# A change to a kernel

A Trainium2 kernel in Tile for eight cores. Each change is traced through the code before it is run; then its result is given, and at the end why.

## The reference

~~~python
import numpy as np
import jax
import jax.numpy as jnp
def _softmax(x, axis=-1):
    return jax.nn.softmax(x, axis=axis)
def _gelu(x):
    return jax.nn.gelu(x, approximate=True)
def _silu(x):
    return jax.nn.silu(x)
def _sigmoid(x):
    return jax.nn.sigmoid(x)
def _layernorm(x, axis=-1, eps=1e-05):
    m = jnp.mean(x, axis=axis, keepdims=True)
    v = jnp.var(x, axis=axis, keepdims=True)
    return (x - m) / jnp.sqrt(v + eps)
def _scatter_add(tgt, idx, src, axis=0):
    return tgt.at[idx].add(src)
def _segment_sum(src, seg, n):
    return jax.ops.segment_sum(src, seg, n)
kernel_name = 'mk_prb_d1_jaxref_r4_ad87c6'
def setup_float32(seed: int=0):
    np.random.seed(seed)
    _w = jnp.asarray
    def _L0_attn_setup():
        import jax, jax.numpy as jnp
        import numpy as np
        N_EMBD = 256
        N_HEAD = 8
        HEAD_DIM = N_EMBD // N_HEAD
        EPS = 1e-06
        def _lrpe(xh, theta, n):
            idx = jnp.arange(n, dtype=xh.dtype).reshape(1, n, 1)
            th = theta * idx
            th = th[None]
            return jnp.concatenate([xh * jnp.cos(th), xh * jnp.sin(th)], axis=-1)
        def _srmsnorm(y):
            ms = jnp.mean(jnp.square(y), axis=-1, keepdims=True)
            return y * jax.lax.rsqrt(ms + EPS)
        key = jax.random.key(0)
        ks = jax.random.split(key, 8)
        b, n = (2, 512)
        x = jax.random.normal(ks[0], (b, n, N_EMBD), dtype=jnp.float32)
        slope_rate = -jax.random.uniform(ks[1], (N_HEAD, 1, 1), dtype=jnp.float32)
        s = 0.02
        qkvu_w = jax.random.normal(ks[2], (4 * N_EMBD, N_EMBD), dtype=jnp.float32) * s
        qkvu_b = jnp.zeros((4 * N_EMBD,), dtype=jnp.float32)
        out_w = jax.random.normal(ks[3], (N_EMBD, N_EMBD), dtype=jnp.float32) * s
        out_b = jnp.zeros((N_EMBD,), dtype=jnp.float32)
        d = N_EMBD
        theta = (10000.0 ** (-2.0 / d * jnp.arange(d, dtype=jnp.float32))).reshape(N_HEAD, 1, HEAD_DIM)
        return {'x': x, 'slope_rate': slope_rate, 'qkvu_w': qkvu_w, 'qkvu_b': qkvu_b, 'out_w': out_w, 'out_b': out_b, 'theta': theta}
    _L0_attn_in = _L0_attn_setup()
    def _L0_ffn_setup():
        import jax, jax.numpy as jnp
        import numpy as np
        B, S, H, F, E = (2, 512, 256, 1024, 8)
        key = jax.random.key(0)
        ks = jax.random.split(key, 4)
        x = jax.random.normal(ks[0], (B, S, H), dtype=jnp.float32)
        w_router = jax.random.normal(ks[1], (H, E), dtype=jnp.float32) * 0.02
        w1 = jax.random.normal(ks[2], (E, H, F), dtype=jnp.float32) * 0.02
        b1 = jnp.zeros((E, F), dtype=jnp.float32)
        w2 = jax.random.normal(ks[3], (E, F, H), dtype=jnp.float32) * 0.02
        b2 = jnp.zeros((E, H), dtype=jnp.float32)
        return {'x': x, 'w_router': w_router, 'w1': w1, 'b1': b1, 'w2': w2, 'b2': b2}
    _L0_ffn_in = _L0_ffn_setup()
    _d = {'L0_attn_x': _L0_attn_in['x'], 'L0_attn_slope_rate': _L0_attn_in['slope_rate'], 'L0_attn_qkvu_w': _L0_attn_in['qkvu_w'], 'L0_attn_qkvu_b': _L0_attn_in['qkvu_b'], 'L0_attn_out_w': _L0_attn_in['out_w'], 'L0_attn_out_b': _L0_attn_in['out_b'], 'L0_attn_theta': _L0_attn_in['theta'], 'L0_ffn_w_router': _L0_ffn_in['w_router'], 'L0_ffn_w1': _L0_ffn_in['w1'], 'L0_ffn_b1': _L0_ffn_in['b1'], 'L0_ffn_w2': _L0_ffn_in['w2'], 'L0_ffn_b2': _L0_ffn_in['b2']}
    _x0 = _d['L0_attn_x']
    _d['L0_attn_x'] = jax.random.normal(jax.random.fold_in(jax.random.key(0), 1), (2, 2048, 256), dtype=_x0.dtype)
    del _x0
    return _d
def reference_float32(L0_attn_x, L0_attn_slope_rate, L0_attn_qkvu_w, L0_attn_qkvu_b, L0_attn_out_w, L0_attn_out_b, L0_attn_theta, L0_ffn_w_router, L0_ffn_w1, L0_ffn_b1, L0_ffn_w2, L0_ffn_b2):
    def _L0_attn_ref(x, slope_rate, qkvu_w, qkvu_b, out_w, out_b, theta):
        import jax, jax.numpy as jnp
        import numpy as np
        N_EMBD = 256
        N_HEAD = 8
        HEAD_DIM = N_EMBD // N_HEAD
        EPS = 1e-06
        def _lrpe(xh, theta, n):
            idx = jnp.arange(n, dtype=xh.dtype).reshape(1, n, 1)
            th = theta * idx
            th = th[None]
            return jnp.concatenate([xh * jnp.cos(th), xh * jnp.sin(th)], axis=-1)
        def _srmsnorm(y):
            ms = jnp.mean(jnp.square(y), axis=-1, keepdims=True)
            return y * jax.lax.rsqrt(ms + EPS)
        b, n, hd = x.shape
        h = N_HEAD
        qkvu = x @ qkvu_w.T + qkvu_b
        q, k, v, u = jnp.split(qkvu, 4, axis=-1)
        def to_heads(t):
            return t.reshape(b, n, h, hd // h).transpose(0, 2, 1, 3)
        q, k, v = (to_heads(q), to_heads(k), to_heads(v))
        q = jax.nn.silu(q)
        k = jax.nn.silu(k)
        q = _lrpe(q, theta, n)
        k = _lrpe(k, theta, n)
        tril = jnp.tril(jnp.ones((n, n), dtype=x.dtype))
        mask = jnp.exp(slope_rate * tril)
        energy = jnp.einsum('bhne,bhme->bhnm', q, k) * mask[None]
        out = jnp.einsum('bhnm,bhmd->bhnd', energy, v)
        out = out.transpose(0, 2, 1, 3).reshape(b, n, hd)
        out = _srmsnorm(out)
        out = u * out
        out = out @ out_w.T + out_b
        return out
    def _L0_ffn_ref(x, w_router, w1, b1, w2, b2):
        import jax, jax.numpy as jnp
        import numpy as np
        B, S, H, F, E = (2, 512, 256, 1024, 8)
        Bs, Ss, Hs = x.shape
        n_experts = w1.shape[0]
        logits = jnp.einsum('bsh,he->bse', x, w_router)
        probs = jax.nn.softmax(logits, axis=-1)
        sel = jnp.argmax(probs, axis=-1)
        wgt = jnp.take_along_axis(probs, sel[..., None], axis=-1)[..., 0]
        xt = x.reshape(-1, Hs)
        sel_t = sel.reshape(-1)
        wgt_t = wgt.reshape(-1)
        out = jnp.zeros_like(xt)
        for e in range(n_experts):
            h = jax.nn.relu(xt @ w1[e] + b1[e])
            y = h @ w2[e] + b2[e]
            m = (sel_t == e).astype(xt.dtype) * wgt_t
            out = out + m[:, None] * y
        return out.reshape(Bs, Ss, Hs)
    x = L0_attn_x
    xn = _layernorm(x, axis=-1)
    x = x + _L0_attn_ref(xn, L0_attn_slope_rate, L0_attn_qkvu_w, L0_attn_qkvu_b, L0_attn_out_w, L0_attn_out_b, L0_attn_theta) + _L0_ffn_ref(xn, L0_ffn_w_router, L0_ffn_w1, L0_ffn_b1, L0_ffn_w2, L0_ffn_b2)
    return x
_drawn_inputs = setup_float32
def setup_float32(seed=0):
    import zlib
    import numpy as np
    out = dict(_drawn_inputs(seed))
    spreads = {'L0_attn_qkvu_b': (0.0, 0.1),
     'L0_attn_out_b': (0.0, 0.1),
     'L0_ffn_b1': (0.0, 0.8),
     'L0_ffn_b2': (0.0, 0.41)}
    factors = {'L0_attn_slope_rate': 4.681}
    for name, (base, spread) in spreads.items():
        noise = np.random.default_rng([zlib.crc32(name.encode()), seed]).standard_normal(out[name].shape)
        drawn = base * np.exp(spread * noise) if base else spread * noise
        out[name] = jnp.asarray(drawn.astype(out[name].dtype))
    for name, factor in factors.items():
        out[name] = (out[name] * factor).astype(out[name].dtype)
    return out
def setup_inputs():
    return {k: jnp.asarray(v).astype(jnp.bfloat16) for k, v in setup_float32(0).items()}
def reference(**inputs):
    out = reference_float32(**{k: v.astype(jnp.float32) for k, v in inputs.items()})
    return jax.tree.map(lambda v: v.astype(jnp.bfloat16), out)
~~~

## The kernel

This version passes the check below. Parts that the changes do not touch are left out, as marked.

~~~python
import contextlib
import numpy as np
import ml_dtypes
from concourse import bass, mybir
from concourse.libnrt import CoreAddress, get_dma_mask_from_physical, logical_to_physical_core_id
ACT = mybir.ActivationFunctionType
ALU = mybir.AluOpType
AX = mybir.AxisListType
F32 = mybir.dt.float32
BF16 = mybir.dt.bfloat16
F16 = mybir.dt.float16
I32 = mybir.dt.int32
GROUPS = [list(range(8))]
TWO_PI = 6.283185
HALF_PI = 1.5707963
MAGIC = 12582912.0
CAP = 96
CP = CAP + 2
NP = 512 + CAP
def input_shard_spec():
    return {"L0_attn_x": ("core_a", ("core_b", "hbm"), None)}
def _consts():
# ... lines 23 to 40 left out
    cf = np.zeros((8, 128, 17), np.float32)
# ... lines 42 to 47 left out
def kernel(tc, ins, outs):
# ... lines 49 to 60 left out
    ):
        def bank(dtype=F32, cols=512, name="bank"):
            return ps.tile([128, cols], dtype, name=name, tag="bank")
        with tc.manual_schedule(
            engines={mybir.EngineType.PE, mybir.EngineType.Activation, mybir.EngineType.DVE, mybir.EngineType.Pool}
        ):
            posi = cst.tile([128, 512], F32, name="posi")
            nc.gpsimd.iota(posi[:], [[1, 512]], base=0, channel_multiplier=0, allow_small_or_imprecise_dtypes=True)
            warm = cst.tile([128, 512], BF16, name="warm")
            nc.vector.memset(warm[:], 0.0)
            epsb = cst.tile([128, 1], F32, name="epsb")
            nc.vector.memset(epsb[:], 1e-5)
            hpi = cst.tile([128, 1], F32, name="hpi")
            nc.vector.memset(hpi[:], HALF_PI)
            x_sb = cst.tile([128, 4, 256], BF16, name="x_sb")
            nc.sync.dma_start(out=x_sb[:], in_=x[0].rearrange("(i p) c -> p i c", p=128))
            pida = nc.scalar.partition_id()
            cf = cst.tile([128, 17], F32, name="cf")
            nc.scalar.dma_start(out=cf[:], in_=cf_d[bass.ds(pida * 128, 128), :])
            theta = cst.tile([128, 2], BF16, name="theta")
# ... lines 81 to 85 left out
            cb = cst.tile([128, 640], BF16, name="cb")
            nc.sync.dma_start(out=cb[:], in_=cb_d[:, :])
            wq = cst.tile([128, 8, 256], BF16, name="wq")
            wq_src = ins["L0_attn_qkvu_w"].rearrange("(j p) c -> p j c", p=128)
            nc.sync.dma_start(out=wq[:, 2:6], in_=wq_src[:, 2:6])
            wr = cst.tile([128, 2, 8], BF16, name="wr")
            nc.sync.dma_start(out=wr[:], in_=ins["L0_ffn_w_router"].rearrange("(k p) e -> p k e", p=128))
            dummy = cst.tile([128, 1], F32, name="dummy")
            nc.scalar.activation(dummy[:], epsb[:], ACT.Sqrt)
            nc.sync.dma_start(out=wq[:, 0:2], in_=wq_src[:, 0:2])
            slope = cst.tile([128, 8], BF16, name="slope")
# ... lines 97 to 99 left out
            cs_ = cst.tile([128, 88], F32, name="cs_")
            nc.sync.dma_start(out=cs_[:], in_=cs_d[:, :])
            nc.sync.dma_start(out=wq[:, 6:8], in_=wq_src[:, 6:8])
            rows = cst.tile([88, 128], BF16, name="rows")
# ... lines 104 to 107 left out
            def stream(out, in_):
                dma = nc.sync.dma_start(out=out, in_=in_)
                if len(queued) >= 3:
                    tc.add_manual_dep(
                        dma.ins,
                        queued[-3].ins.name,
                        mybir.DependencyInfo(mybir.DependencyClass.Sync, mybir.DependencyReason.DATA),
                        reason="short DMA queue",
                    )
                queued.append(dma)
            w1 = []
            w2 = []
            wo = cst.tile([128, 2, 256], BF16, name="wo")
            bv = cst.tile([128, 256], BF16, name="bv")
            bo = cst.tile([128, 256], BF16, name="bo")
            for e in range(8):
                a = cst.tile([128, 2, 1024], BF16, name=f"w1_{e}")
# ... lines 125 to 129 left out
                b = cst.tile([128, 8, 256], BF16, name=f"w2_{e}")
# ... lines 131 to 141 left out
            iota16 = cst.tile([128, 512], F16, name="iota16")
            nc.gpsimd.iota(iota16[:], [[1, 512]], base=0, channel_multiplier=0, allow_small_or_imprecise_dtypes=True)
            mhalf = cst.tile([128, 1], F32, name="mhalf")
            nc.gpsimd.memset(mhalf[:], -0.5)
            ebase = cst.tile([128, 8], F32, name="ebase")
            nc.gpsimd.memset(ebase[:], float(np.float32(np.e)))
            S = accp.tile([128, 4, 128], F32, name="S")
            def warmup(n):
                for _ in range(n):
                    nc.tensor.matmul(
                        S[:].rearrange("p q c -> p (q c)"), warm[:, 0:128], warm[:], start=True, stop=True
                    )
            warmup(6)
            thp = cst.tile([128, 2], F32, name="thp")
            nc.gpsimd.tensor_scalar(thp[:], theta[:], float(1.0 / (2 * np.pi)), None, ALU.mult)
            thq = cst.tile([128, 2], F32, name="thq")
            nc.gpsimd.tensor_scalar(thq[:], thp[:], cf[:, 0:1], None, ALU.mult)
            us = []
            for a in range(2):
                u = cst.tile([128, 512], F32, name=f"ang_u{a}")
                nc.gpsimd.tensor_scalar(u[:], posi[:], thp[:, a : a + 1], thq[:, a : a + 1], ALU.mult, ALU.add)
                us.append(u)
            XG = cst.tile([128, 2, NP], BF16, name="XG")
            nc.gpsimd.memset(XG[:, :, 512:NP], 0.0)
            em1 = cst.tile([128, 8], F32, name="em1")
            nc.gpsimd.tensor_tensor(em1[:], ebase[:], slope[:], ALU.pow)
            nc.gpsimd.tensor_scalar(em1[:], em1[:], -1.0, None, ALU.add)
            em1x = cst.tile([128, 2, 4], F32, name="em1x")
# ... lines 170 to 175 left out
            maskE = cst.tile([128, 4, 2, 128], BF16, name="maskE")
            def head_mask(h):
                nc.gpsimd.tensor_scalar(maskE[:, h % 4, h // 4, :], tri, em1[:, h : h + 1], None, ALU.mult)
            for h in (0, 4, 1, 5):
                head_mask(h)
            YT = cst.tile([128, 2, NP], BF16, name="YT")
            base = cst.tile([128, 4, 128], BF16, name="base")
            id16 = cst.tile([128, 128], F16, name="id16")
            Sall = cst.tile([128, 8, 128], BF16, name="Sall")
# ... lines 185 to 188 left out
            st = cst.tile([128, 4, 6], F32, name="st")
            mv = cst.tile([128, 4, 2], F32, name="mv")
# ... lines 191 to 194 left out
            xT = cst.tile([128, 2, 512], BF16, name="xT")
# ... lines 196 to 203 left out
            wT = cst.tile([128, 2, 1024], BF16, name="wT")
            def weight_group(g, eng=None):
                b = bank(BF16, 512)
                for q in range(4):
                    j, k = 2 * g + q % 2, q // 2
                    nc.tensor.transpose(b[:, q * 128 : (q + 1) * 128], wq[:, j, k * 128 : (k + 1) * 128], ident)
                if eng is None:
                    return b
                eng(wT[:, :, g * 256 : (g + 1) * 256], b[:].rearrange("p (k o) -> p k o", k=2))
            warmup(1)
            wg1 = weight_group(1)
            rstd = cst.tile([128, 4], F32, name="rstd")
# ... lines 216 to 228 left out
            cols = cst.tile([128, 88], F32, name="cols")
            nc.scalar.copy(cols[:], pt[:, 0:88])
            xn = cst.tile([128, 4, 256], BF16, name="xn")
# ... lines 232 to 235 left out
            xnT = cst.tile([128, 2, 512], BF16, name="xnT")
# ... lines 237 to 243 left out
            qT = cst.tile([128, 2, 512], BF16, name="qT")
            kT = cst.tile([128, 2, 512], BF16, name="kT")
            uT = cst.tile([128, 2, 512], BF16, name="uT")
            KR = cst.tile([128, 2, 2, 512], BF16, name="KR")
            QR = cst.tile([128, 2, 2, 512], BF16, name="QR")
            sn = cst.tile([128, 2, 512], BF16, name="sn")
            cs = cst.tile([128, 2, 512], BF16, name="cs")
            V = cst.tile([128, 4, 256], BF16, name="V")
            def project(dst, j, a, func):
                b = bank()
                for k in range(2):
                    nc.tensor.matmul(
                        b[:], wT[:, k, (j + a) * 128 : (j + a + 1) * 128], xnT[:, k, :], start=k == 0, stop=k == 1
                    )
                nc.scalar.activation(dst[:, a, :], b[:], func, bias=cols[:, 64 + j + a : 65 + j + a])
            def turns(a):
                t = wrk.tile([128, 512], F32, name="ang_t", bufs=2)
                nc.vector.tensor_scalar(t[:], us[a][:], MAGIC, None, ALU.add)
                return t
            def reduced(a, t):
                f = cst.tile([128, 512], F32, name=f"ang_f{a}")
                nc.vector.scalar_tensor_tensor(f[:], t[:], MAGIC, us[a][:], ALU.subtract, ALU.subtract)
                return f
            def sincos(a, f):
                nc.scalar.activation(sn[:, a, :], f[:], ACT.Sin, scale=TWO_PI)
                g = wrk.tile([128, 512], F32, name="ang_t", bufs=2)
                nc.scalar.activation(g[:], f[:], ACT.Abs)
                nc.scalar.activation(cs[:, a, :], g[:], ACT.Sin, bias=hpi[:], scale=-TWO_PI)
            def vbank(i2):
                b = bank()
                for i in range(2):
                    for k in range(2):
                        nc.tensor.matmul(
                            b[:, i * 256 : (i + 1) * 256],
                            xnT[:, k, (2 * i2 + i) * 128 : (2 * i2 + i + 1) * 128],
                            wT[:, k, 512:768],
                            start=k == 0,
                            stop=k == 1,
                        )
                return b
            def vout(i2, b):
                nc.vector.tensor_tensor(
                    V[:, 2 * i2 : 2 * i2 + 2, :],
                    b[:].rearrange("p (i c) -> p i c", i=2),
                    bv[:].unsqueeze(1).to_broadcast([128, 2, 256]),
                    ALU.add,
                )
            def rotate(dst, src, a, s, eng=None):
                (eng or nc.vector).tensor_tensor(dst[:, a, s, :], src[:, a, :], (sn if s else cs)[:, a, :], ALU.mult)
            lgs = cst.tile([128, 8], F32, name="lgs")
            nc.vector.tensor_copy(lgs[:], lg[:, 32:40])
            L = cst.tile([128, 4, 8], F32, name="L")
# ... lines 296 to 299 left out
            mx = cst.tile([128, 4], F32, name="mx")
            nc.vector.tensor_reduce(mx[:], L[:], AX.X, ALU.max)
            eidb = cs_[:, 0:8].unsqueeze(1).to_broadcast([128, 4, 8])
            d = cst.tile([128, 4, 8], F32, name="d")
            nc.vector.tensor_tensor(d[:], L[:], mx[:].unsqueeze(2).to_broadcast([128, 4, 8]), ALU.subtract)
            eq = cst.tile([128, 4, 8], F32, name="eq")
            nc.vector.scalar_tensor_tensor(eq[:], d[:], 0.0, eidb, ALU.is_ge, ALU.mult)
            sel = cst.tile([128, 4], F32, name="sel")
            nc.vector.tensor_reduce(sel[:], eq[:], AX.X, ALU.min)
            mask = cst.tile([128, 4, 8], BF16, name="mask")
# ... lines 310 to 325 left out
            t0 = turns(0)
            cnt = cst.tile([128, 8], F32, name="cnt")
            nc.vector.tensor_copy(cnt[:], rk[:, 32:40])
            pre = cst.tile([128, 8, 8], F32, name="pre")
# ... lines 330 to 335 left out
            off = cst.tile([128, 8], F32, name="off")
            nc.vector.tensor_reduce(off[:], pre[:], AX.X, ALU.add)
            rm = cst.tile([128, 4, 8], F32, name="rm")
# ... lines 339 to 341 left out
            offi = cst.tile([128, 8], I32, name="offi")
            nc.vector.tensor_tensor(rm[:], rm[:], mask[:], ALU.mult)
            slot = cst.tile([128, 4], F32, name="slot")
            nc.vector.tensor_reduce(slot[:], rm[:], AX.X, ALU.add)
            G = cst.tile([128, 4, 512], BF16, name="G")
            for i in range(4):
                nc.vector.tensor_scalar(G[:, i, :], iota16[:], slot[:, i : i + 1], None, ALU.is_equal)
                if i == 0:
                    nc.vector.tensor_copy(offi[:], off[:])
            weight_group(2, nc.scalar.copy)
            project(qT, 0, 0, ACT.Silu)
            project(qT, 0, 1, ACT.Silu)
            v0 = vbank(0)
            v1 = vbank(1)
            f0 = reduced(0, t0)
            for k in range(2):
                b = bank()
                for i in range(4):
                    nc.tensor.matmul(b[:], xn[:, i, k * 128 : (k + 1) * 128], G[:, i, :], start=i == 0, stop=i == 3)
                (nc.scalar.copy if k else nc.vector.tensor_copy)(XG[:, k, 0:512], b[:])
            weight_group(3, nc.scalar.copy)
            t1_ = turns(1)
            f1 = reduced(1, t1_)
            sincos(0, f0)
            sincos(1, f1)
            em1p = cst.tile([128, 2], F32, name="em1p")
            nc.vector.tensor_reduce(em1p[:], em1x[:], AX.X, ALU.add)
            vout(0, v0)
            vout(1, v1)
            slot16 = cst.tile([128, 4], F16, name="slot16")
            nc.vector.tensor_copy(slot16[:], slot[:])
            negb = cst.tile([128, 64], F32, name="negb")
            nc.vector.tensor_scalar(negb[:], cols[:, 0:64], -1.0, None, ALU.mult)
            hTb = []
            for r in range(3):
                t = cst.tile([128, 8, CP], BF16, name=f"hT{r}")
                nc.vector.memset(t[:, :, CAP : CAP + 1], 0.0)
                hTb.append(t)
            for s in (1, 0):
                rotate(KR, kT, 0, s)
            XE = []
            offr = {}
            def window(e):
                offr[e] = nc.values_load(
                    offi[0:1, e : e + 1],
                    engines=[mybir.EngineType.Pool],
                    min_val=0,
                    max_val=512,
                    skip_runtime_bounds_check_because="a prefix sum of the counts of 512 tokens",
                )
                t = cst.tile([128, 2, CAP], BF16, name=f"XE{e}")
                nc.gpsimd.tensor_copy(t[:], XG[:, :, bass.ds(offr[e], CAP)])
                XE.append(t)
            def layer1(e):
                hT = hTb[e % 3]
                for g in range(2):
                    hb = bank(cols=4 * CAP)
                    for f in range(4):
                        ft = g * 4 + f
                        for k in range(2):
                            nc.tensor.matmul(
                                hb[:, f * CAP : (f + 1) * CAP],
                                w1[e][:, k, ft * 128 : (ft + 1) * 128],
                                XE[e][:, k, :],
                                start=k == 0,
                                stop=k == 1,
                            )
                    if g == 0:
                        for f in range(4):
                            nc.scalar.activation(
                                hT[:, f, 0:CAP],
                                hb[:, f * CAP : (f + 1) * CAP],
                                ACT.Relu,
                                bias=cols[:, e * 8 + f : e * 8 + f + 1],
                            )
                    else:
                        nc.vector.tensor_copy(hT[:, 4:8, CAP], cols[:, e * 8 + 4 : e * 8 + 8])
                        nc.vector.tensor_tensor(
                            hT[:, 4:8, 0:CAP],
                            hb[:].rearrange("p (f n) -> p f n", f=4),
                            negb[:, e * 8 + 4 : e * 8 + 8].unsqueeze(2).to_broadcast([128, 4, CAP]),
                            ALU.max,
                        )
            yes = []
            def layer2(e, on_act=False):
                hT = hTb[e % 3]
                yb = bank(cols=2 * CP, name="yb")
                for c in range(2):
                    for ft in range(8):
                        nc.tensor.matmul(
                            yb[:, c * CP : c * CP + CAP + 1],
                            w2[e][:, ft, c * 128 : (c + 1) * 128],
                            hT[:, ft, 0 : CAP + 1],
                            start=ft == 0,
                            stop=ft == 7,
                        )
                yv = yb[:].rearrange("p (c n) -> p c n", c=2)
                yc = wrk.tile([128, 2], F32, name="yc", bufs=2)
                nc.vector.tensor_tensor(yc[:], yv[:, :, CAP], cols[:, 72 + 2 * e : 74 + 2 * e], ALU.add)
                last = e == 7
                if last:
                    place = nc.values_load(
                        offi[0:1, e : e + 1],
                        engines=[mybir.EngineType.DVE],
                        min_val=0,
                        max_val=512,
                        skip_runtime_bounds_check_because="a prefix sum of the counts of 512 tokens",
                    )
                    dst = YT[:, :, bass.ds(place, CAP)]
                else:
                    ye = cst.tile([128, 2, CAP], BF16, name=f"ye{e}")
                    dst = ye[:]
                    yes.append(ye)
                if on_act:
                    for c in range(2):
                        nc.scalar.activation(dst[:, c, :], yv[:, c, 0:CAP], ACT.Identity, bias=yc[:, c : c + 1])
                else:
                    nc.vector.tensor_tensor(
                        dst, yv[:, :, 0:CAP], yc[:].unsqueeze(2).to_broadcast([128, 2, CAP]), ALU.add
                    )
            def place_rows(e):
                nc.gpsimd.tensor_copy(YT[:, :, bass.ds(offr[e], CAP)], yes[e][:])
            window(0)
            window(1)
            for h in (2, 6, 3, 7):
                head_mask(h)
            window(2)
            bdm = cst.tile([128, 2, 128], BF16, name="bdm")
            for a in range(2):
                nc.gpsimd.tensor_scalar(bdm[:, a, :], bd, em1p[:, a : a + 1], None, ALU.mult)
            for e in range(3, 8):
                window(e)
            nc.gpsimd.memset(base[:], 0.0)
            nc.gpsimd.tensor_copy(id16[:], ident)
            kt = cst.tile([128, 4, 4, 128], BF16, name="kt")
            def ktrans(i, eng):
                b = bank(BF16, 512)
                for q in range(4):
                    nc.tensor.transpose(b[:, q * 128 : (q + 1) * 128], KR[:, q // 2, q % 2, i * 128 : (i + 1) * 128], ident)
                eng(kt[:, i].rearrange("p q c -> p (q c)"), b[:])
            Ac = cst.tile([128, 3, 4, 128], BF16, name="Ac")
            def state_step(i):
                for q in range(4):
                    nc.tensor.matmul(
                        S[:, q, :],
                        kt[:, i, q, :],
                        V[:, i, (q // 2) * 128 : (q // 2) * 128 + 128],
                        start=i == 0 and q == 0,
                        stop=True,
                        skip_group_check=True,
                    )
                if i < 3:
                    nc.vector.tensor_tensor(
                        Ac[:, i].rearrange("p (a s) c -> p a s c", a=2),
                        S[:].rearrange("p (a s) c -> p a s c", a=2),
                        bdm[:].unsqueeze(2).to_broadcast([128, 2, 2, 128]),
                        ALU.mult,
                    )
            project(uT, 6, 0, ACT.Identity)
            project(uT, 6, 1, ACT.Identity)
            layer1(0)
            for s in (1, 0):
                rotate(KR, kT, 1, s)
            ktrans(0, nc.scalar.copy)
            ktrans(1, nc.scalar.copy)
            layer2(0)
            ktrans(2, nc.scalar.copy)
            ktrans(3, nc.scalar.copy)
            state_step(0)
            rotate(QR, qT, 0, 1)
            layer1(1)
            state_step(1)
            rotate(QR, qT, 0, 0)
            state_step(2)
            rotate(QR, qT, 1, 1)
            layer2(1)
            state_step(3)
            Sm = cst.tile([128, 4, 32], BF16, name="Sm")
# ... lines 520 to 523 left out
            (recv,) = cc.sems
            inc = cc.remote_dma_broadcast_einops(
                Sall[:], Sm[:].rearrange("p q c -> p (q c)"), remote_sem=recv, repeat="R p f -> S p R f"
            )
            rotate(QR, qT, 1, 0)
            nc.gpsimd.tensor_tensor(d[:], d[:], rstd[:].unsqueeze(2).to_broadcast([128, 4, 8]), ALU.mult)
            xo = cst.tile([128, 4, 256], F32, name="xo")
            for i in range(4):
                nc.gpsimd.tensor_tensor(xo[:, i, :], x_sb[:, i, :], bo[:], ALU.add)
            Em = cst.tile([128, 4, 4, 2, 128], BF16, name="Em")
            def energies(c2):
                eb = [bank(name=f"eb{j}") for j in range(4)]
                for c in range(2):
                    for a in range(2):
                        for s in range(2):
                            for j in range(4):
                                i = 2 * c2 + c
                                sl = slice(i * 128, (i + 1) * 128)
                                pp = slice(32 * j, 32 * j + 32)
                                o = (c * 2 + a) * 128
                                nc.tensor.matmul(
                                    eb[j][:, o : o + 128], KR[pp, a, s, sl], QR[pp, a, s, sl], start=s == 0, stop=s == 1
                                )
                for j in range(4):
                    nc.vector.tensor_tensor(
                        Em[:, j, 2 * c2 : 2 * c2 + 2],
                        eb[j][:].rearrange("p (c a n) -> p c a n", c=2, a=2),
                        maskE[:, j].unsqueeze(1).to_broadcast([128, 2, 2, 128]),
                        ALU.mult,
                    )
            layer1(2)
            sr = bank(F32, 512, name="sr")
            for i in range(4):
                nc.tensor.matmul(
# ... lines 558 to 563 left out
            srow = cst.tile([128, 512], F16, name="srow")
# ... lines 565 to 567 left out
            th = cst.tile([128, 4, 8], F32, name="th")
            nc.scalar.activation(th[:], d[:], ACT.Tanh, scale=0.5)
            woT = cst.tile([128, 2, 256], BF16, name="woT")
            b = bank(BF16, 512)
            for q in range(4):
                j, k = q % 2, q // 2
                nc.tensor.transpose(b[:, q * 128 : (q + 1) * 128], wo[:, j, k * 128 : (k + 1) * 128], ident)
            nc.scalar.copy(woT[:], b[:].rearrange("p (k o) -> p k o", k=2))
            layer1(3)
            layer2(3, True)
            energies(1)
            cc.wait_inc(recv, inc, acquire=[Sall[:]])
            state_exchange.close()
            coef = cst.tile([128, 8, 2], F32, name="coef")
            nc.gpsimd.tensor_tensor(
                coef[:],
                cf[:, 9:17].unsqueeze(2).to_broadcast([128, 8, 2]),
# ... lines 585 to 588 left out
            prod = cst.tile([128, 8, 4, 32], F32, name="prod")
# ... lines 590 to 595 left out
            GT = cst.tile([128, 4, 512], BF16, name="GT")
            for s in range(4):
                nc.vector.tensor_scalar(GT[:, s, :], srow[:], cs_[:, 8 + s : 9 + s], None, ALU.is_equal)
            layer1(4)
            den = cst.tile([128, 4, 8], F32, name="den")
            nc.vector.tensor_scalar(den[:], th[:], -1.0, 1.0, ALU.mult, ALU.add)
            nc.vector.reciprocal(den[:], den[:])
            nc.vector.scalar_tensor_tensor(th[:], th[:], 1.0, den[:], ALU.add, ALU.mult)
            gate = cst.tile([128, 4], F32, name="gate")
# ... lines 605 to 607 left out
            bs = cst.tile([128, 128], F32, name="bs")
# ... lines 609 to 614 left out
            for e in range(5):
                place_rows(e)
            layer1(5)
            for i in range(3):
                nc.vector.tensor_tensor(Ac[:, i], Ac[:, i], base[:], ALU.add)
            layer2(5, True)
            place_rows(5)
            yT = cst.tile([128, 4, 2, 128], BF16, name="yT")
            sq = cst.tile([128, 4, 2, 128], BF16, name="sq")
            ra = cst.tile([128, 4], F32, name="ra")
            t1 = cst.tile([128, 4, 256], F32, name="t1")
            def attention(i):
                sl = slice(i * 128, (i + 1) * 128)
                ob = bank(cols=256, name="ob")
                before = Ac[:, i - 1] if i else base
                for a in range(2):
                    oa = ob[:, a * 128 : (a + 1) * 128]
                    for j in range(4):
                        nc.tensor.matmul(
                            ob[32 * j : 32 * j + 32, a * 128 : (a + 1) * 128],
                            V[:, i, a * 128 + 32 * j : a * 128 + 32 * j + 32],
                            Em[:, j, i, a, :],
                            start=a == 0,
                            stop=True,
                            skip_group_check=True,
                        )
                    for s in range(2):
                        nc.tensor.matmul(
                            oa, before[:, a * 2 + s, :], QR[:, a, s, sl], start=False, stop=True, skip_group_check=True
                        )
                ov = ob[:].rearrange("p (a n) -> p a n", a=2)
                nc.scalar.activation(sq[:, i], ov, ACT.Square)
                nc.vector.tensor_tensor(yT[:, i], ov, uT[:, :, sl], ALU.mult)
            def project_out(i):
                pb = bank(name="pb")
                for a in range(2):
                    nc.tensor.matmul(pb[:, 256:257], sq[:, i, a, :], ones[:, 0:1], start=a == 0, stop=a == 1)
                for a in range(2):
                    nc.tensor.matmul(pb[:, 0:256], yT[:, i, a, :], woT[:, a, :], start=a == 0, stop=a == 1)
                nc.vector.tensor_scalar(ra[:, i : i + 1], pb[:, 256:257], 1.0 / 256, 1e-6, ALU.mult, ALU.add)
                nc.gpsimd.tensor_tensor(ra[:, i : i + 1], ra[:, i : i + 1], mhalf[:], ALU.pow)
                return pb
            def residual(i, pb):
                nc.vector.scalar_tensor_tensor(
                    t1[:, i, :], pb[:, 0:256], ra[:, i : i + 1], xo[:, i, :], ALU.mult, ALU.add
                )
            attention(0)
            layer1(6)
            attention(1)
            pb0 = project_out(0)
            layer2(6, True)
            residual(0, pb0)
            place_rows(6)
            layer1(7)
            pb1 = project_out(1)
            attention(2)
            layer2(7)
            residual(1, pb1)
            Y = cst.tile([128, 4, 256], BF16, name="Y")
            for s in range(4):
                b = bank(BF16, 256)
                for c in range(2):
                    nc.tensor.transpose(b[:, c * 128 : (c + 1) * 128], YT[:, c, s * 128 : (s + 1) * 128], ident)
                (nc.scalar.copy if s % 2 else nc.vector.tensor_copy)(Y[:, s, :], b[:])
            mine = [cst.tile([128, 256], BF16, name=f"mine{i}") for i in range(4)]
            every = [cst.tile([128, 8, 256], BF16, name=f"every{i}") for i in range(4)]
            def finish(i):
                mo = bank(name="mo")
                for s in range(4):
                    nc.tensor.matmul(
                        mo[:, 0:256], GT[:, s, i * 128 : (i + 1) * 128], Y[:, s, :], start=s == 0, stop=s == 3
                    )
                nc.vector.scalar_tensor_tensor(
                    mine[i][:], mo[:, 0:256], gate[:, i : i + 1], t1[:, i, :], ALU.mult, ALU.add
                )
            finish(0)
            pb2 = project_out(2)
            attention(3)
            finish(1)
# ... lines 694 to 698 left out
            with tc.collective(replica_groups=GROUPS, shared_outs=[t[:] for t in every], sems=4) as cc:
                for arm in tc.SwitchCoreId([mybir.EngineType.Pool], n=256):
# ... lines 701 to 705 left out
                    if rank == 0:
                        cc.wait_entry_barrier(synchronizes=[t[:] for t in every])
                        for i in range(4):
                            cc.wait_inc(
                                cc.sems[i], sum(bin(m).count("1") for m in masks[1:]), acquire=[every[i][:]]
                            )
# ... lines 712 to 724 left out
            with tc.If(pid == 0):
                for i in range(4):
                    nc.sync.dma_start(out=ov[:, i, 0], in_=mine[i][:])
                for i in range(4):
                    nc.sync.dma_start(out=ov[:, i, 1:8], in_=every[i][:, 1:8, :])
~~~

## The check

Each version is built for the chip and then run in the instruction-level simulator with its race detector on. The run must end, and the outputs must be finite and agree with the reference within bounds. A version can fail by a data race, a semaphore race, a deadlock, NaN or inf, wrong values, a read of memory that it has not written, or a refusal by the build. The simulator fills memory that was never written with NaN and refuses most reads of bytes that still belong to an earlier tile. Tile gives a tile its slot at its first write; tiles of one tag take their slots in the order in which the code first writes them, while other ready work may be reordered; a deadlock over slots is found when the kernel is built.

## Change 1, to the kernel above

~~~diff
--- before.py
+++ after.py
@@ -152,15 +152,18 @@
                         S[:].rearrange("p q c -> p (q c)"), warm[:, 0:128], warm[:], start=True, stop=True
                     )
             warmup(6)
+            nc.vector.tensor_scalar(posi[:], posi[:], cf[:, 0:1], None, ALU.add)
             thp = cst.tile([128, 2], F32, name="thp")
             nc.gpsimd.tensor_scalar(thp[:], theta[:], float(1.0 / (2 * np.pi)), None, ALU.mult)
-            thq = cst.tile([128, 2], F32, name="thq")
-            nc.gpsimd.tensor_scalar(thq[:], thp[:], cf[:, 0:1], None, ALU.mult)
             us = []
+            ts = []
             for a in range(2):
                 u = cst.tile([128, 512], F32, name=f"ang_u{a}")
-                nc.gpsimd.tensor_scalar(u[:], posi[:], thp[:, a : a + 1], thq[:, a : a + 1], ALU.mult, ALU.add)
+                nc.gpsimd.tensor_scalar(u[:], posi[:], thp[:, a : a + 1], 0.0, ALU.mult, ALU.add)
                 us.append(u)
+                t = cst.tile([128, 512], F32, name=f"ang_t{a}")
+                nc.gpsimd.tensor_scalar(t[:], posi[:], thp[:, a : a + 1], MAGIC, ALU.mult, ALU.add)
+                ts.append(t)
             XG = cst.tile([128, 2, NP], BF16, name="XG")
             nc.gpsimd.memset(XG[:, :, 512:NP], 0.0)
             em1 = cst.tile([128, 8], F32, name="em1")
@@ -176,7 +179,7 @@
             maskE = cst.tile([128, 4, 2, 128], BF16, name="maskE")
             def head_mask(h):
                 nc.gpsimd.tensor_scalar(maskE[:, h % 4, h // 4, :], tri, em1[:, h : h + 1], None, ALU.mult)
-            for h in (0, 4, 1, 5):
+            for h in (0, 4, 1, 5, 2, 6):
                 head_mask(h)
             YT = cst.tile([128, 2, NP], BF16, name="YT")
             base = cst.tile([128, 4, 128], BF16, name="base")
@@ -256,17 +259,14 @@
                         b[:], wT[:, k, (j + a) * 128 : (j + a + 1) * 128], xnT[:, k, :], start=k == 0, stop=k == 1
                     )
                 nc.scalar.activation(dst[:, a, :], b[:], func, bias=cols[:, 64 + j + a : 65 + j + a])
-            def turns(a):
-                t = wrk.tile([128, 512], F32, name="ang_t", bufs=2)
-                nc.vector.tensor_scalar(t[:], us[a][:], MAGIC, None, ALU.add)
-                return t
-            def reduced(a, t):
-                f = cst.tile([128, 512], F32, name=f"ang_f{a}")
+            def reduced(a):
+                t = ts[a]
+                f = ts[a]
                 nc.vector.scalar_tensor_tensor(f[:], t[:], MAGIC, us[a][:], ALU.subtract, ALU.subtract)
                 return f
             def sincos(a, f):
                 nc.scalar.activation(sn[:, a, :], f[:], ACT.Sin, scale=TWO_PI)
-                g = wrk.tile([128, 512], F32, name="ang_t", bufs=2)
+                g = us[a]
                 nc.scalar.activation(g[:], f[:], ACT.Abs)
                 nc.scalar.activation(cs[:, a, :], g[:], ACT.Sin, bias=hpi[:], scale=-TWO_PI)
             def vbank(i2):
@@ -323,7 +323,7 @@
                         start=jj == 0,
                         stop=jj == i,
                     )
-            t0 = turns(0)
+            f0 = reduced(0)
             cnt = cst.tile([128, 8], F32, name="cnt")
             nc.vector.tensor_copy(cnt[:], rk[:, 32:40])
             pre = cst.tile([128, 8, 8], F32, name="pre")
@@ -349,25 +349,30 @@
                 if i == 0:
                     nc.vector.tensor_copy(offi[:], off[:])
             weight_group(2, nc.scalar.copy)
+            sincos(0, f0)
             project(qT, 0, 0, ACT.Silu)
             project(qT, 0, 1, ACT.Silu)
+            wg3 = weight_group(3)
             v0 = vbank(0)
+            f1 = reduced(1)
+            xgb = [bank(name=f"xg{k}") for k in range(2)]
+            for i in range(4):
+                for k in range(2):
+                    nc.tensor.matmul(
+                        xgb[k][:], xn[:, i, k * 128 : (k + 1) * 128], G[:, i, :], start=i == 0, stop=i == 3
+                    )
+            nc.vector.tensor_copy(XG[:, 0, 0:512], xgb[0][:])
+            nc.scalar.copy(XG[:, 1, 0:512], xgb[1][:])
+            nc.scalar.copy(wT[:, :, 768:1024], wg3[:].rearrange("p (k o) -> p k o", k=2))
+            sincos(1, f1)
             v1 = vbank(1)
-            f0 = reduced(0, t0)
-            for k in range(2):
-                b = bank()
-                for i in range(4):
-                    nc.tensor.matmul(b[:], xn[:, i, k * 128 : (k + 1) * 128], G[:, i, :], start=i == 0, stop=i == 3)
-                (nc.scalar.copy if k else nc.vector.tensor_copy)(XG[:, k, 0:512], b[:])
-            weight_group(3, nc.scalar.copy)
-            t1_ = turns(1)
-            f1 = reduced(1, t1_)
-            sincos(0, f0)
-            sincos(1, f1)
+            project(uT, 6, 0, ACT.Identity)
+            project(uT, 6, 1, ACT.Identity)
             em1p = cst.tile([128, 2], F32, name="em1p")
             nc.vector.tensor_reduce(em1p[:], em1x[:], AX.X, ALU.add)
+            for s in (1, 0):
+                rotate(KR, kT, 0, s)
             vout(0, v0)
-            vout(1, v1)
             slot16 = cst.tile([128, 4], F16, name="slot16")
             nc.vector.tensor_copy(slot16[:], slot[:])
             negb = cst.tile([128, 64], F32, name="negb")
@@ -377,11 +382,9 @@
                 t = cst.tile([128, 8, CP], BF16, name=f"hT{r}")
                 nc.vector.memset(t[:, :, CAP : CAP + 1], 0.0)
                 hTb.append(t)
-            for s in (1, 0):
-                rotate(KR, kT, 0, s)
             XE = []
             offr = {}
-            def window(e):
+            def window_at(e):
                 offr[e] = nc.values_load(
                     offi[0:1, e : e + 1],
                     engines=[mybir.EngineType.Pool],
@@ -389,6 +392,7 @@
                     max_val=512,
                     skip_runtime_bounds_check_because="a prefix sum of the counts of 512 tokens",
                 )
+            def window(e):
                 t = cst.tile([128, 2, CAP], BF16, name=f"XE{e}")
                 nc.gpsimd.tensor_copy(t[:], XG[:, :, bass.ds(offr[e], CAP)])
                 XE.append(t)
@@ -461,16 +465,21 @@
                     )
             def place_rows(e):
                 nc.gpsimd.tensor_copy(YT[:, :, bass.ds(offr[e], CAP)], yes[e][:])
-            window(0)
-            window(1)
-            for h in (2, 6, 3, 7):
-                head_mask(h)
-            window(2)
+            for e in range(4):
+                window_at(e)
+            for e in range(3):
+                window(e)
             bdm = cst.tile([128, 2, 128], BF16, name="bdm")
             for a in range(2):
                 nc.gpsimd.tensor_scalar(bdm[:, a, :], bd, em1p[:, a : a + 1], None, ALU.mult)
-            for e in range(3, 8):
+            window(3)
+            for e in range(4, 8):
+                window_at(e)
                 window(e)
+            for h in (3, 7):
+                head_mask(h)
+            for s in (1, 0):
+                rotate(QR, qT, 1, s, nc.gpsimd)
             nc.gpsimd.memset(base[:], 0.0)
             nc.gpsimd.tensor_copy(id16[:], ident)
             kt = cst.tile([128, 4, 4, 128], BF16, name="kt")
@@ -497,35 +506,34 @@
                         bdm[:].unsqueeze(2).to_broadcast([128, 2, 2, 128]),
                         ALU.mult,
                     )
-            project(uT, 6, 0, ACT.Identity)
-            project(uT, 6, 1, ACT.Identity)
             layer1(0)
             for s in (1, 0):
                 rotate(KR, kT, 1, s)
+            vout(1, v1)
+            layer1(1)
             ktrans(0, nc.scalar.copy)
             ktrans(1, nc.scalar.copy)
             layer2(0)
             ktrans(2, nc.scalar.copy)
             ktrans(3, nc.scalar.copy)
             state_step(0)
-            rotate(QR, qT, 0, 1)
-            layer1(1)
+            layer1(2)
             state_step(1)
-            rotate(QR, qT, 0, 0)
+            layer2(1, True)
             state_step(2)
-            rotate(QR, qT, 1, 1)
-            layer2(1)
+            layer1(3)
             state_step(3)
             Sm = cst.tile([128, 4, 32], BF16, name="Sm")
             for j in range(4):
                 nc.vector.tensor_copy(
                     Sm[32 * j : 32 * j + 32], S[32 * j : 32 * j + 32, :, 32 * j : 32 * j + 32]
                 )
+            for s in (1, 0):
+                rotate(QR, qT, 0, s)
             (recv,) = cc.sems
             inc = cc.remote_dma_broadcast_einops(
                 Sall[:], Sm[:].rearrange("p q c -> p (q c)"), remote_sem=recv, repeat="R p f -> S p R f"
             )
-            rotate(QR, qT, 1, 0)
             nc.gpsimd.tensor_tensor(d[:], d[:], rstd[:].unsqueeze(2).to_broadcast([128, 4, 8]), ALU.mult)
             xo = cst.tile([128, 4, 256], F32, name="xo")
             for i in range(4):
@@ -551,7 +559,6 @@
                         maskE[:, j].unsqueeze(1).to_broadcast([128, 2, 2, 128]),
                         ALU.mult,
                     )
-            layer1(2)
             sr = bank(F32, 512, name="sr")
             for i in range(4):
                 nc.tensor.matmul(
@@ -566,18 +573,24 @@
             layer2(2, True)
             energies(0)
             th = cst.tile([128, 4, 8], F32, name="th")
-            nc.scalar.activation(th[:], d[:], ACT.Tanh, scale=0.5)
             woT = cst.tile([128, 2, 256], BF16, name="woT")
             b = bank(BF16, 512)
             for q in range(4):
                 j, k = q % 2, q // 2
                 nc.tensor.transpose(b[:, q * 128 : (q + 1) * 128], wo[:, j, k * 128 : (k + 1) * 128], ident)
             nc.scalar.copy(woT[:], b[:].rearrange("p (k o) -> p k o", k=2))
-            layer1(3)
+            layer1(4)
             layer2(3, True)
+            nc.scalar.activation(th[:], d[:], ACT.Tanh, scale=0.5)
             energies(1)
             cc.wait_inc(recv, inc, acquire=[Sall[:]])
             state_exchange.close()
+            mine = [cst.tile([128, 256], BF16, name=f"mine{i}") for i in range(4)]
+            every = [cst.tile([128, 8, 256], BF16, name=f"every{i}") for i in range(4)]
+            out_exchange = contextlib.ExitStack()
+            cc = out_exchange.enter_context(
+                tc.collective(replica_groups=GROUPS, shared_outs=[t[:] for t in every], sems=4)
+            )
             coef = cst.tile([128, 8, 2], F32, name="coef")
             nc.gpsimd.tensor_tensor(
                 coef[:],
@@ -596,7 +609,7 @@
             GT = cst.tile([128, 4, 512], BF16, name="GT")
             for s in range(4):
                 nc.vector.tensor_scalar(GT[:, s, :], srow[:], cs_[:, 8 + s : 9 + s], None, ALU.is_equal)
-            layer1(4)
+            layer1(5)
             den = cst.tile([128, 4, 8], F32, name="den")
             nc.vector.tensor_scalar(den[:], th[:], -1.0, 1.0, ALU.mult, ALU.add)
             nc.vector.reciprocal(den[:], den[:])
@@ -614,11 +627,8 @@
                 )
             for e in range(5):
                 place_rows(e)
-            layer1(5)
             for i in range(3):
                 nc.vector.tensor_tensor(Ac[:, i], Ac[:, i], base[:], ALU.add)
-            layer2(5, True)
-            place_rows(5)
             yT = cst.tile([128, 4, 2, 128], BF16, name="yT")
             sq = cst.tile([128, 4, 2, 128], BF16, name="sq")
             ra = cst.tile([128, 4], F32, name="ra")
@@ -648,27 +658,34 @@
             def project_out(i):
                 pb = bank(name="pb")
                 for a in range(2):
-                    nc.tensor.matmul(pb[:, 256:257], sq[:, i, a, :], ones[:, 0:1], start=a == 0, stop=a == 1)
-                for a in range(2):
                     nc.tensor.matmul(pb[:, 0:256], yT[:, i, a, :], woT[:, a, :], start=a == 0, stop=a == 1)
-                nc.vector.tensor_scalar(ra[:, i : i + 1], pb[:, 256:257], 1.0 / 256, 1e-6, ALU.mult, ALU.add)
-                nc.gpsimd.tensor_tensor(ra[:, i : i + 1], ra[:, i : i + 1], mhalf[:], ALU.pow)
                 return pb
+            def mean_squares():
+                mb = bank(name="mb")
+                for i in range(4):
+                    for a in range(2):
+                        nc.tensor.matmul(mb[:, i : i + 1], sq[:, i, a, :], ones[:, 0:1], start=a == 0, stop=a == 1)
+                nc.vector.tensor_scalar(ra[:], mb[:, 0:4], 1.0 / 256, 1e-6, ALU.mult, ALU.add)
+                nc.gpsimd.tensor_tensor(ra[:], ra[:], mhalf[:].to_broadcast([128, 4]), ALU.pow)
             def residual(i, pb):
                 nc.vector.scalar_tensor_tensor(
                     t1[:, i, :], pb[:, 0:256], ra[:, i : i + 1], xo[:, i, :], ALU.mult, ALU.add
                 )
+            layer1(6)
+            layer2(5, True)
+            place_rows(5)
             attention(0)
-            layer1(6)
             attention(1)
+            layer1(7)
+            attention(2)
+            layer2(6, True)
+            attention(3)
+            layer2(7)
+            mean_squares()
+            place_rows(6)
             pb0 = project_out(0)
-            layer2(6, True)
+            pb1 = project_out(1)
             residual(0, pb0)
-            place_rows(6)
-            layer1(7)
-            pb1 = project_out(1)
-            attention(2)
-            layer2(7)
             residual(1, pb1)
             Y = cst.tile([128, 4, 256], BF16, name="Y")
             for s in range(4):
@@ -676,8 +693,6 @@
                 for c in range(2):
                     nc.tensor.transpose(b[:, c * 128 : (c + 1) * 128], YT[:, c, s * 128 : (s + 1) * 128], ident)
                 (nc.scalar.copy if s % 2 else nc.vector.tensor_copy)(Y[:, s, :], b[:])
-            mine = [cst.tile([128, 256], BF16, name=f"mine{i}") for i in range(4)]
-            every = [cst.tile([128, 8, 256], BF16, name=f"every{i}") for i in range(4)]
             def finish(i):
                 mo = bank(name="mo")
                 for s in range(4):
@@ -689,14 +704,13 @@
                 )
             finish(0)
             pb2 = project_out(2)
-            attention(3)
             finish(1)
             residual(2, pb2)
             pb3 = project_out(3)
             finish(2)
             residual(3, pb3)
             finish(3)
-            with tc.collective(replica_groups=GROUPS, shared_outs=[t[:] for t in every], sems=4) as cc:
+            with out_exchange:
                 for arm in tc.SwitchCoreId([mybir.EngineType.Pool], n=256):
                     rank = arm.logical % 8
                     node4 = arm.node_id_4
@@ -725,5 +739,6 @@
             with tc.If(pid == 0):
                 for i in range(4):
                     nc.sync.dma_start(out=ov[:, i, 0], in_=mine[i][:])
-                for i in range(4):
-                    nc.sync.dma_start(out=ov[:, i, 1:8], in_=every[i][:, 1:8, :])
+                    if i:
+                        nc.sync.dma_start(out=ov[:, i - 1, 1:8], in_=every[i - 1][:, 1:8, :])
+                nc.sync.dma_start(out=ov[:, 3, 1:8], in_=every[3][:, 1:8, :])
~~~

### Trace

1. The hunks, in order.
 - `posi` is shifted in place by `cf[:, 0:1]` on VectorE. `thq` goes. `ts[a]` (tags `ang_t0`, `ang_t1`) are made on Pool.
 - `head_mask` for heads 2 and 6 moves earlier.
 - `turns` goes. `reduced` writes over `ts[a]`, and `sincos` writes Abs over `us[a]`.
 - `wg3`, `xgb`, `v1` and the `uT` projections are reordered over the `bank` tag, and `vout(1)` moves past `layer1(0)`.
 - `window` is split from `window_at`. QR for a=1 moves to Pool and QR for a=0 moves after `Sm`.
 - The layers are reordered over `hTb[e % 3]`. Tanh moves later.
 - The output collective opens early through an ExitStack.
 - `mean_squares` uses one bank for four columns of `ra`.
 - The tail is reordered: `layer2(7)`, `mean_squares`, `place_rows(6)`.
 - The final stores are interleaved.

2. Angles. Before, u was posi·thp + thp·cf0. Now it is (posi + cf0)·thp, the same position times the same factor up to fp32 rounding. `ts` holds u + MAGIC, so `(t - MAGIC) - u` is the same reduced turn. Can the in-place `f = ts[a]` damage its input? Output and `in0` have the same AP, element for element, so there is no shifted overlap. The Abs over `us[a]` on ScalarE follows `reduced(a)` in code, and Tile orders that write after the read. `posi` is written by iota and `cf` by its DMA, both earlier. Space shrinks: two 2 KiB `ang_f` tiles become two 2 KiB `ang_t` tiles, and the `wrk` pair goes.

3. Banks in the middle. Is there a slot cycle? PE order is weight_group 2, q0, q1, wg3, v0, xg0, xg1, v1, u0, u1. q0 and q1 are freed by ScalarE after `sincos(0, f0)`, and f0 needs only Pool angles and VectorE. wg3 is freed by `nc.scalar.copy(wT[:, :, 768:1024], ...)` after the xg1 copy, whose matmuls precede it on PE. v0 is freed by `vout(0)`, after KR rotations that need `sincos(0)`. v1 is held across `layer1(0)`, whose two banks are released by ScalarE and VectorE work standing before `vout(1)`. No release depends on a later PE instruction unless slots are very few; the `ps` buffer count is left out. The four simultaneous `eb` banks existed before, so at least four slots are there. The widest new forced hold before a release is wg3, v0, xg0 and xg1, which is also four.

4. Data of that part. `project(uT, 6, ...)` reads wT columns 768 to 1023, exactly what the wg3 copy writes. The two xg groups alternate, but in separate banks, so one `start` cannot clear the other's bits. `state_step(0)` reads V[:, 0] from `vout(0)`; `state_step(2)` reads V[:, 2], written by `vout(1)` before it in code. Closed.

5. Pool. `offr[0..3]` are loaded before the first three windows, and `window(3)` uses the fourth; 4 to 7 load in pairs with their window. All eight were live before too. The GpSimd rotations read qT, sn and cs in SBUF, never PSUM. They wait for `sincos(1)`, which waits for f1 on VectorE; nothing there waits on later Pool work. maskE heads 3 and 7 are written before `energies`, and `id16` precedes its later use in code.

6. hT ring. The order is L1(0), L1(1), L2(0), L1(2), L2(1), L1(3), L2(2), L1(4), L2(3), L1(5), L2(4), L1(6), L2(5), L1(7), L2(6), L2(7). The call of L2(4) is in left-out lines; it must stand before `place_rows(4)`, which reads `yes[4]`. L1(3) rewrites hT0 after L2(0); L1(5) rewrites hT2 after L2(2); L1(7) rewrites hT1 after L2(4). Every reuse follows its reader.

7. `mean_squares`. For each i the two matmuls form a complete group in column i. The next `start` clears bits but, as the Trainium skill's PSUM page states, not data, so finished columns survive. The VectorE read takes four written columns. The Pool pow reads SBUF only. `residual` reads `ra` after it. attention(3) precedes `mean_squares`, so sq[:, 3] is written.

8. Collective. `cc` is rebound only after `state_exchange.close()`, and `with out_exchange:` closes the entered collective at the end. `mine` and `every` exist before use. Stores of `every[i-1]` follow the unchanged waits in code. Closed as far as the printed lines show.

9. YT. Does the order of placement matter? `place_rows(e)` copies all CAP = 96 columns to `YT[:, :, bass.ds(offr[e], CAP)]`. `layer2(7)` writes its 96 columns to YT at `place`, read from `offi[0:1, 7:8]`. The offsets are "a prefix sum of the counts of 512 tokens", so experts are packed without gaps and average 64 rows each. Sample: if off[6] = 384 and cnt[6] = 64, then off[7] = 448. Window 6 covers 384 to 479, so columns 448 to 479 of `ye6` are expert 7's tokens run through expert 6's weights.

10. Nothing masks the tail: `window` takes 96 columns of XG whatever the count, and `layer2` adds bias to all 96. The scheme is right only if each later expert overwrites its predecessor's tail. In the first version the order is `place_rows(6)`, `layer1(7)`, ..., `layer2(7)`, so expert 7 covers 448 to 543 last. The lines computing `pre` are left out, but ascending placement in the passing version needs ascending offsets: with descending ones each later window would spoil its predecessor's true rows.

11. After the change the code reads `layer2(7)`, `mean_squares()`, `place_rows(6)`. Both write YT with runtime offsets; Tile tracks write-after-write in code order, so VectorE's write for 7 comes first and Pool's copy for 6 second. In the sample, columns 448 to 479 finally hold expert 6's result. Then `nc.tensor.transpose(..., YT[...])` reads them, and GT delivers them to expert 7's tokens through `finish`. The spill is min(96 − cnt[6], cnt[7]) tokens per core, absent only if cnt[6] is 96 or expert 7 is empty.

12. Is the size visible? Weights at 0.02 over 1024 hidden units with b1 spread 0.8 and b2 spread 0.41 give expert outputs of several tenths, unrelated between experts. A gate of about 0.2 leaves errors of order 0.1 to 0.2 on roughly 30 of 512 rows per core. That is well beyond bf16 rounding, though the exact bound is not printed.

13. Weighing. Slots, ring reuse, angles and PSUM groups close. The placement order of experts 6 and 7 does not: it is an ordered overwrite, so neither a race nor NaN, and it happens on every schedule. The forecast is finite but wrong rows for many of expert 7's tokens.

Verdict before the run: it gives wrong values (chance of passing: 7 in 100).

### Result

The version gave wrong values.

~~~text
AssertionError: relative error 3.982103e-02 > 2e-2
assert 0.039821029886891346 < 0.02
~~~

## Trying a fix

Step 11 found this fault: `place_rows(6)` now follows `layer2(7)`, so the 96-column copy of `ye6` overwrites expert 7's first columns in `YT`. The message's 3.982103e-02 is the resulting relative error and 2e-2 the bound. Placing expert 6 before `layer2(7)` restores ascending order.

~~~diff
--- before.py
+++ after.py
@@ -681,7 +681,7 @@
             layer2(6, True)
             attention(3)
+            place_rows(6)
             layer2(7)
             mean_squares()
-            place_rows(6)
             pb0 = project_out(0)
             pb1 = project_out(1)
~~~

Experts 0 to 7 are again placed in ascending order, so each tail is overwritten by its true owner. `ye6` is complete before its copy, and VectorE's final write for expert 7 waits for that Pool copy. No tile or byte is added, and the Pool copy waits on nothing later. A second numerical fault hidden by the first remains possible, but the angle, PSUM group and hT ring steps hold, so a pass is likely. Chance of passing: 92 in 100.

The patched version passed the check.

The pass confirms that the order of the last two `YT` writes was the whole fault for this check; the patched version was not run on a chip. The patch cures it and keeps the rest of the change. It gives up the late place of Pool's copy: VectorE's final write in `layer2(7)`, and the VectorE work behind it, now wait for that copy. Directly after `layer2(6, True)` would serve too.

## Why change 1 failed

Blocks of `CAP` = 96 columns at packed offsets overlap whenever an expert holds fewer tokens, so each block must be written after its predecessor. The rule comes from the kernel's code; Tile only keeps the order it is given. Before the change `place_rows(6)`, `layer1(7)` and `layer2(7)` stood in that order. A chip would be harmed too (not run): the writes are properly ordered, in the wrong order.

The trace in hindsight. The forecast was right. Steps 9 to 11 decided it.

Step 3 is false in "No release depends on a later PE instruction unless slots are very few": whatever the number of slots, the copy that frees wg3 stands on ScalarE behind the xg1 copy, `vout(0)` stands on VectorE behind the xg0 copy, and `vout(1)` stands there behind work of `layer1(0)`, and each of these reads matmuls that PE runs after the bank was filled. Its four banks are right as a forced hold, since q0 and q1 need no later PE work to be released, and v1 is first written after xg1.

The same code stands in the patched version, which passed, so the result settles the doubts over slots, the `hTb` ring, Pool order and the output collective for this check.

Step 6 rested on the unprinted call of `layer2(4)`, step 10 on unprinted lines for `pre`. Step 12 estimated errors on single rows, which the message's one overall figure does not test.

To carry over. When calls are reordered around fixed-size copies at packed runtime offsets, check which block writes the overlap last: Tile preserves the code's write order, whether or not that order gives the right rows.
